# Filler matmuls in the tensor engine's tail, meant to keep its clock up between the dense phases

A Trainium2 kernel in raw Bass, reviewed for correctness before it was run.

## The reference

~~~python
import numpy as np
import jax
import jax.numpy as jnp
def _softmax(x, axis=-1):
    return jax.nn.softmax(x, axis=axis)
def _gelu(x):
    return jax.nn.gelu(x, approximate=True)
def _silu(x):
    return jax.nn.silu(x)
def _sigmoid(x):
    return jax.nn.sigmoid(x)
def _layernorm(x, axis=-1, eps=1e-05):
    m = jnp.mean(x, axis=axis, keepdims=True)
    v = jnp.var(x, axis=axis, keepdims=True)
    return (x - m) / jnp.sqrt(v + eps)
def _scatter_add(tgt, idx, src, axis=0):
    return tgt.at[idx].add(src)
def _segment_sum(src, seg, n):
    return jax.ops.segment_sum(src, seg, n)
kernel_name = 'mk_seq_postln_d1_jaxref_r8_e10f01'
def setup_inputs(seed: int=0):
    np.random.seed(seed)
    _w = jnp.asarray
    def _L0_attn_setup():
        import jax, jax.numpy as jnp
        import numpy as np
        EMBED_DIM = 128
        NUM_HEADS = 16
        HEAD_DIM = EMBED_DIM // NUM_HEADS
        WL_CHANNELS = 16
        BATCH = 1
        SEQ = 128
        KERR = 2.7e-18 * 1000000.0
        SCALE = 1.0 / np.sqrt(HEAD_DIM)
        W_INIT = 0.02
        key = jax.random.key(seed)
        ks = jax.random.split(key, 7)
        x = jax.random.normal(ks[0], (BATCH, SEQ, EMBED_DIM), dtype=jnp.float32)
        Wq = jax.random.normal(ks[1], (EMBED_DIM, EMBED_DIM), dtype=jnp.float32) * W_INIT
        Wk = jax.random.normal(ks[2], (EMBED_DIM, EMBED_DIM), dtype=jnp.float32) * W_INIT
        Wv = jax.random.normal(ks[3], (EMBED_DIM, EMBED_DIM), dtype=jnp.float32) * W_INIT
        Wo = jax.random.normal(ks[4], (EMBED_DIM, EMBED_DIM), dtype=jnp.float32) * W_INIT
        bq = jnp.zeros((EMBED_DIM,), jnp.float32)
        bk = jnp.zeros((EMBED_DIM,), jnp.float32)
        bv = jnp.zeros((EMBED_DIM,), jnp.float32)
        bo = jnp.zeros((EMBED_DIM,), jnp.float32)
        phase_modulators = jax.random.normal(ks[5], (WL_CHANNELS, NUM_HEADS), dtype=jnp.float32)
        interference_weights = jnp.ones((WL_CHANNELS,), jnp.float32)
        return {'x': x, 'Wq': Wq, 'bq': bq, 'Wk': Wk, 'bk': bk, 'Wv': Wv, 'bv': bv, 'Wo': Wo, 'bo': bo, 'phase_modulators': phase_modulators, 'interference_weights': interference_weights}
    _L0_attn_in = _L0_attn_setup()
    def _L0_ffn_setup():
        import jax, jax.numpy as jnp
        import numpy as np
        EPS = 1e-05
        def _ln(x, g, b):
            mu = jnp.mean(x, axis=-1, keepdims=True)
            var = jnp.mean(jnp.square(x - mu), axis=-1, keepdims=True)
            return (x - mu) * jax.lax.rsqrt(var + EPS) * g + b
        def _forward(x, index_b, index_t, sw1, sb1, sw2, sb2, sw3, sb3, s_ln_g, s_ln_b, sg_w, sg_b, eg_w, eg_b, exp_bias, ew1, eb1, ew2, eb2, ew3, eb3, sel_ln_g, sel_ln_b):
            x1 = jnp.einsum('btd,hd->bth', x, sw1) + sb1
            x2 = jnp.einsum('btd,hd->bth', x, sw2) + sb2
            sh = _ln(jax.nn.silu(x1) * x2, s_ln_g, s_ln_b)
            shared_out = jnp.einsum('bth,dh->btd', sh, sw3) + sb3
            x_moe = x[index_b, index_t]
            shared_scores = jax.nn.sigmoid(x_moe @ sg_w.T + sg_b)
            expert_scores = jax.nn.sigmoid(x_moe @ eg_w.T + eg_b)
            top1_idx = jnp.argmax(expert_scores + exp_bias, axis=-1)
            top1_score = jnp.take_along_axis(expert_scores, top1_idx[:, None], axis=-1)
            weights = jax.nn.softmax(jnp.concatenate([shared_scores, top1_score], axis=-1), axis=-1)
            shared_w, expert_w = (weights[:, 0], weights[:, 1])
            shared_moe_out = shared_out[index_b, index_t] * shared_w[:, None]
            h1 = jnp.einsum('md,ehd->meh', x_moe, ew1) + eb1
            h2 = jnp.einsum('md,ehd->meh', x_moe, ew2) + eb2
            z = _ln(jax.nn.silu(h1) * h2, sel_ln_g, sel_ln_b)
            out_all = jnp.einsum('meh,edh->med', z, ew3) + eb3
            expert_out = jnp.take_along_axis(out_all, top1_idx[:, None, None], axis=1)[:, 0]
            expert_moe_out = expert_out * expert_w[:, None]
            final_out = shared_out.at[index_b, index_t].set(shared_moe_out + expert_moe_out)
            return final_out
        B, T, D, E, H, M = (2, 256, 128, 8, 64, 256)
        key = jax.random.key(seed)
        ks = jax.random.split(key, 24)
        s = 0.02
        inp = {}
        inp['x'] = jax.random.normal(ks[0], (B, T, D), jnp.float32)
        flat = jnp.arange(M, dtype=jnp.int32) * 2
        inp['index_b'] = flat // T
        inp['index_t'] = flat % T
        inp['sw1'] = jax.random.normal(ks[1], (H, D), jnp.float32) * s
        inp['sb1'] = jnp.zeros((H,), jnp.float32)
        inp['sw2'] = jax.random.normal(ks[2], (H, D), jnp.float32) * s
        inp['sb2'] = jnp.zeros((H,), jnp.float32)
        inp['sw3'] = jax.random.normal(ks[3], (D, H), jnp.float32) * s
        inp['sb3'] = jnp.zeros((D,), jnp.float32)
        inp['s_ln_g'] = jnp.ones((H,), jnp.float32)
        inp['s_ln_b'] = jnp.zeros((H,), jnp.float32)
        inp['sg_w'] = jax.random.normal(ks[4], (1, D), jnp.float32) * s
        inp['sg_b'] = jnp.zeros((1,), jnp.float32)
        inp['eg_w'] = jax.random.normal(ks[5], (E, D), jnp.float32) * s
        inp['eg_b'] = jnp.zeros((E,), jnp.float32)
        inp['exp_bias'] = jnp.zeros((E,), jnp.float32)
        inp['ew1'] = jax.random.normal(ks[6], (E, H, D), jnp.float32) * s
        inp['eb1'] = jnp.zeros((E, H), jnp.float32)
        inp['ew2'] = jax.random.normal(ks[7], (E, H, D), jnp.float32) * s
        inp['eb2'] = jnp.zeros((E, H), jnp.float32)
        inp['ew3'] = jax.random.normal(ks[8], (E, D, H), jnp.float32) * s
        inp['eb3'] = jnp.zeros((E, D), jnp.float32)
        inp['sel_ln_g'] = jnp.ones((H,), jnp.float32)
        inp['sel_ln_b'] = jnp.zeros((H,), jnp.float32)
        return inp
    _L0_ffn_in = _L0_ffn_setup()
    _d = {'L0_attn_x': _L0_attn_in['x'], 'L0_attn_Wq': _L0_attn_in['Wq'], 'L0_attn_bq': _L0_attn_in['bq'], 'L0_attn_Wk': _L0_attn_in['Wk'], 'L0_attn_bk': _L0_attn_in['bk'], 'L0_attn_Wv': _L0_attn_in['Wv'], 'L0_attn_bv': _L0_attn_in['bv'], 'L0_attn_Wo': _L0_attn_in['Wo'], 'L0_attn_bo': _L0_attn_in['bo'], 'L0_attn_phase_modulators': _L0_attn_in['phase_modulators'], 'L0_attn_interference_weights': _L0_attn_in['interference_weights'], 'L0_ffn_index_b': _L0_ffn_in['index_b'], 'L0_ffn_index_t': _L0_ffn_in['index_t'], 'L0_ffn_sw1': _L0_ffn_in['sw1'], 'L0_ffn_sb1': _L0_ffn_in['sb1'], 'L0_ffn_sw2': _L0_ffn_in['sw2'], 'L0_ffn_sb2': _L0_ffn_in['sb2'], 'L0_ffn_sw3': _L0_ffn_in['sw3'], 'L0_ffn_sb3': _L0_ffn_in['sb3'], 'L0_ffn_s_ln_g': _L0_ffn_in['s_ln_g'], 'L0_ffn_s_ln_b': _L0_ffn_in['s_ln_b'], 'L0_ffn_sg_w': _L0_ffn_in['sg_w'], 'L0_ffn_sg_b': _L0_ffn_in['sg_b'], 'L0_ffn_eg_w': _L0_ffn_in['eg_w'], 'L0_ffn_eg_b': _L0_ffn_in['eg_b'], 'L0_ffn_exp_bias': _L0_ffn_in['exp_bias'], 'L0_ffn_ew1': _L0_ffn_in['ew1'], 'L0_ffn_eb1': _L0_ffn_in['eb1'], 'L0_ffn_ew2': _L0_ffn_in['ew2'], 'L0_ffn_eb2': _L0_ffn_in['eb2'], 'L0_ffn_ew3': _L0_ffn_in['ew3'], 'L0_ffn_eb3': _L0_ffn_in['eb3'], 'L0_ffn_sel_ln_g': _L0_ffn_in['sel_ln_g'], 'L0_ffn_sel_ln_b': _L0_ffn_in['sel_ln_b']}
    _x0 = _d['L0_attn_x']
    _d['L0_attn_x'] = jax.random.normal(jax.random.fold_in(jax.random.key(seed), 1), (8, 512, 128), dtype=_x0.dtype)
    del _x0
    return _d
def reference(L0_attn_x, L0_attn_Wq, L0_attn_bq, L0_attn_Wk, L0_attn_bk, L0_attn_Wv, L0_attn_bv, L0_attn_Wo, L0_attn_bo, L0_attn_phase_modulators, L0_attn_interference_weights, L0_ffn_index_b, L0_ffn_index_t, L0_ffn_sw1, L0_ffn_sb1, L0_ffn_sw2, L0_ffn_sb2, L0_ffn_sw3, L0_ffn_sb3, L0_ffn_s_ln_g, L0_ffn_s_ln_b, L0_ffn_sg_w, L0_ffn_sg_b, L0_ffn_eg_w, L0_ffn_eg_b, L0_ffn_exp_bias, L0_ffn_ew1, L0_ffn_eb1, L0_ffn_ew2, L0_ffn_eb2, L0_ffn_ew3, L0_ffn_eb3, L0_ffn_sel_ln_g, L0_ffn_sel_ln_b):
    def _L0_attn_ref(x, Wq, bq, Wk, bk, Wv, bv, Wo, bo, phase_modulators, interference_weights):
        import jax, jax.numpy as jnp
        import numpy as np
        EMBED_DIM = 128
        NUM_HEADS = 16
        HEAD_DIM = EMBED_DIM // NUM_HEADS
        WL_CHANNELS = 16
        BATCH = 1
        SEQ = 128
        KERR = 2.7e-18 * 1000000.0
        SCALE = 1.0 / np.sqrt(HEAD_DIM)
        W_INIT = 0.02
        B, S, E = x.shape
        H, D = (NUM_HEADS, HEAD_DIM)
        def proj(W, b):
            y = jnp.einsum('bse,ef->bsf', x, W) + b
            return y.reshape(B, S, H, D).transpose(0, 2, 1, 3)
        Q = proj(Wq, bq)
        K = proj(Wk, bk)
        V = proj(Wv, bv)
        cos_pm = jnp.cos(phase_modulators)
        def wl_step(acc, wl):
            cpm, iw = wl
            m = cpm[None, :, None, None]
            Qw = Q * m
            Kw = K * m
            scores = jnp.einsum('bhqd,bhkd->bhqk', Qw, Kw) * SCALE
            scores = scores * jnp.cos(KERR * scores * scores)
            attn = jax.nn.softmax(scores, axis=-1)
            out = jnp.einsum('bhqk,bhkd->bhqd', attn, V)
            return (acc + out * iw, None)
        acc0 = jnp.zeros((B, H, S, D), x.dtype)
        acc, _ = jax.lax.scan(wl_step, acc0, (cos_pm, interference_weights))
        combined = acc / WL_CHANNELS
        combined = combined.transpose(0, 2, 1, 3).reshape(B, S, E)
        return jnp.einsum('bse,ef->bsf', combined, Wo) + bo
    def _L0_ffn_ref(x, index_b, index_t, sw1, sb1, sw2, sb2, sw3, sb3, s_ln_g, s_ln_b, sg_w, sg_b, eg_w, eg_b, exp_bias, ew1, eb1, ew2, eb2, ew3, eb3, sel_ln_g, sel_ln_b):
        import jax, jax.numpy as jnp
        import numpy as np
        EPS = 1e-05
        def _ln(x, g, b):
            mu = jnp.mean(x, axis=-1, keepdims=True)
            var = jnp.mean(jnp.square(x - mu), axis=-1, keepdims=True)
            return (x - mu) * jax.lax.rsqrt(var + EPS) * g + b
        def _forward(x, index_b, index_t, sw1, sb1, sw2, sb2, sw3, sb3, s_ln_g, s_ln_b, sg_w, sg_b, eg_w, eg_b, exp_bias, ew1, eb1, ew2, eb2, ew3, eb3, sel_ln_g, sel_ln_b):
            x1 = jnp.einsum('btd,hd->bth', x, sw1) + sb1
            x2 = jnp.einsum('btd,hd->bth', x, sw2) + sb2
            sh = _ln(jax.nn.silu(x1) * x2, s_ln_g, s_ln_b)
            shared_out = jnp.einsum('bth,dh->btd', sh, sw3) + sb3
            x_moe = x[index_b, index_t]
            shared_scores = jax.nn.sigmoid(x_moe @ sg_w.T + sg_b)
            expert_scores = jax.nn.sigmoid(x_moe @ eg_w.T + eg_b)
            top1_idx = jnp.argmax(expert_scores + exp_bias, axis=-1)
            top1_score = jnp.take_along_axis(expert_scores, top1_idx[:, None], axis=-1)
            weights = jax.nn.softmax(jnp.concatenate([shared_scores, top1_score], axis=-1), axis=-1)
            shared_w, expert_w = (weights[:, 0], weights[:, 1])
            shared_moe_out = shared_out[index_b, index_t] * shared_w[:, None]
            h1 = jnp.einsum('md,ehd->meh', x_moe, ew1) + eb1
            h2 = jnp.einsum('md,ehd->meh', x_moe, ew2) + eb2
            z = _ln(jax.nn.silu(h1) * h2, sel_ln_g, sel_ln_b)
            out_all = jnp.einsum('meh,edh->med', z, ew3) + eb3
            expert_out = jnp.take_along_axis(out_all, top1_idx[:, None, None], axis=1)[:, 0]
            expert_moe_out = expert_out * expert_w[:, None]
            final_out = shared_out.at[index_b, index_t].set(shared_moe_out + expert_moe_out)
            return final_out
        return _forward(x, index_b, index_t, sw1, sb1, sw2, sb2, sw3, sb3, s_ln_g, s_ln_b, sg_w, sg_b, eg_w, eg_b, exp_bias, ew1, eb1, ew2, eb2, ew3, eb3, sel_ln_g, sel_ln_b)
    x = L0_attn_x
    x = _layernorm(x + _L0_attn_ref(x, L0_attn_Wq, L0_attn_bq, L0_attn_Wk, L0_attn_bk, L0_attn_Wv, L0_attn_bv, L0_attn_Wo, L0_attn_bo, L0_attn_phase_modulators, L0_attn_interference_weights), axis=-1)
    x = _layernorm(x + _L0_ffn_ref(x, L0_ffn_index_b, L0_ffn_index_t, L0_ffn_sw1, L0_ffn_sb1, L0_ffn_sw2, L0_ffn_sb2, L0_ffn_sw3, L0_ffn_sb3, L0_ffn_s_ln_g, L0_ffn_s_ln_b, L0_ffn_sg_w, L0_ffn_sg_b, L0_ffn_eg_w, L0_ffn_eg_b, L0_ffn_exp_bias, L0_ffn_ew1, L0_ffn_eb1, L0_ffn_ew2, L0_ffn_eb2, L0_ffn_ew3, L0_ffn_eb3, L0_ffn_sel_ln_g, L0_ffn_sel_ln_b), axis=-1)
    return x
_drawn_inputs = setup_inputs
def setup_inputs(seed=0):
    import zlib
    import numpy as np
    out = dict(_drawn_inputs(seed))
    spreads = {'L0_attn_bq': (0.0, 0.8),
     'L0_attn_bk': (0.0, 2.0),
     'L0_attn_bv': (0.0, 0.37),
     'L0_attn_bo': (0.0, 0.1),
     'L0_attn_interference_weights': (1.0, 0.6),
     'L0_ffn_sb1': (0.0, 0.1),
     'L0_ffn_sb2': (0.0, 0.1),
     'L0_ffn_sb3': (0.0, 0.1),
     'L0_ffn_s_ln_g': (1.0, 0.2),
     'L0_ffn_s_ln_b': (0.0, 0.481),
     'L0_ffn_eg_b': (0.0, 0.8),
     'L0_ffn_exp_bias': (0.0, 0.1),
     'L0_ffn_eb1': (0.0, 0.8),
     'L0_ffn_eb2': (0.0, 0.8),
     'L0_ffn_eb3': (0.0, 0.69),
     'L0_ffn_sel_ln_g': (1.0, 0.6),
     'L0_ffn_sel_ln_b': (0.0, 0.8)}
    factors = {'L0_attn_Wq': 8.0,
     'L0_attn_Wk': 8.0,
     'L0_attn_Wv': 8.0,
     'L0_attn_Wo': 2.883,
     'L0_attn_phase_modulators': 8.0,
     'L0_ffn_sg_w': 95.34,
     'L0_ffn_eg_w': 4.593,
     'L0_ffn_ew1': 2.945,
     'L0_ffn_ew2': 2.891,
     'L0_ffn_ew3': 2.697}
    for name, (base, spread) in spreads.items():
        noise = np.random.default_rng([zlib.crc32(name.encode()), seed]).standard_normal(out[name].shape)
        drawn = base * np.exp(spread * noise) if base else spread * noise
        out[name] = jnp.asarray(drawn.astype(out[name].dtype))
    for name, factor in factors.items():
        out[name] = (out[name] * factor).astype(out[name].dtype)
    return out
~~~

## The kernel before

This version passed the check below.

Parts that the change does not touch are left out, as marked.

~~~python
from contextlib import ExitStack
import numpy as np
import concourse.bass as bass
from concourse import mybir
ALU = mybir.AluOpType
ACT = mybir.ActivationFunctionType
AX = mybir.AxisListType
F32 = mybir.dt.float32
F32R = mybir.dt.float32r
I32 = mybir.dt.int32
I16 = mybir.dt.int16
BF16 = mybir.dt.bfloat16
P = 128
B, S, E = 8, 512, 128
H, D = 16, 8
W = 16
HID = 64
EXPERTS = 8
M = 256
NB = 4
NG = B // NB
T = S // P
GT = NB * T
NT = B * T
UNITS = NG * H
L = 32
SCALE = float(1.0 / np.sqrt(D))
EPS = 1e-5
MAGIC = float(1.5 * 2 ** 23)
TWO_PI_PARTS = (6.28125, 0.0019350051879882812, 3.019916050561733e-07)
RSQRT_MAGIC = float(0x5f3759df)
NEWTON_STEPS = 3
SLOTS = 3
W_GROUPS = [(0, 3), (3, 3), (6, 3), (9, 3), (12, 3), (15, 1)]
WA = W - 1
X_COLS = NB * S
SHARED_B = 2
ACT_LAST = T * X_COLS - (NB - SHARED_B) * S
PIECES = T + 1
LOG2_E = float(np.log2(np.e))
LOWEST_Y = -126.0
EXP2_A, EXP2_B, EXP2_C, EXP2_D = 5.5933580, 42.364143, 197.45122, 12068.066
EXP2_ONE = 12068.069
PIECE_OPS = 7
PIECE_LINKS = 5
PIECE_STEPS = {0: (0, 3), 1: (3, 5), 2: (5, 6), 3: (6, 8), 4: (8, 10), 5: (10, 12), 6: (12, 15), 7: (15, 18), 8: (18, 19),
               9: (19, 21), 10: (21, 22), 11: (22, 24), 12: (24, 27), 13: (27, 31), 14: (31, 35)}
PRODUCT_STEPS = {5: 0, 7: 1, 10: 2, 14: 3, WA + 1: 4}
COPY_STEPS = {2: 0, 5: 1, 8: 2, 11: 3, 14: 4, WA + 1: 5}
TURN_STEPS = {4: 0, 7: 1, 10: 2, 13: 3, WA: 4, WA + 2: 5}
LAST_PIECE_STEPS = {0: (0, 3), 1: (3, 5), 2: (5, 7), 3: (7, 10), 4: (10, 12), 5: (12, 15), 6: (15, 18), 7: (18, 20),
                    8: (20, 23), 9: (23, 26), 10: (26, 28), 11: (28, 31), 12: (31, 35)}
LAST_PRODUCT_STEPS = {4: 0, 7: 1, 9: 2, 12: 3, 14: 4}
LAST_COPY_STEPS = {2: 0, 5: 1, 8: 2, 11: 3, 13: 4, 14: 5}
LAST_TURN_STEPS = {4: 0, 7: 1, 10: 2, 13: 3, 14: 4, WA: 5}
NWG = len(W_GROUPS)
GROUP_AT = [0, 1, 2, 3, 5, 4]
FIRST_OF = {w0: g for g, (w0, n) in enumerate(W_GROUPS)}
LAST_OF = {w0 + n - 1: g for g, (w0, n) in enumerate(W_GROUPS)}
SLOT_OF = {w: w - w0 for w0, n in W_GROUPS for w in range(w0, w0 + n)}
# ... lines 61 to 65 left out
R_M = D
R_AUG = D + 1
A = D + 1
VPAD = (SLOTS - 1) * A
LOOP_TILES, LOOP_CHUNKS = 2, GT // 2
TAIL_TILES, TAIL_CHUNKS = 4, GT // 4
HALF = TAIL_CHUNKS // 2
KERR = 2.7e-18 * 1e6
COS_ONE = 2.0 ** -12 / KERR * 0.99
B_LINKS = 5
FFW_LOADS = 15
E_LOADS = 16 * 11
ALL_STORED = 16 * (1 + LOOP_CHUNKS + 2)
MOE_DONE = 6
FF_STEPS = {12: 1, 13: 2, 14: 2.5, 15: 3, 16: 4, 23: 5, 24: 5.5, 25: 5.7, 27: 6, 28: 7, 29: 7.5}
NORMS = 3
EXPERTS_STEP = 8
FF_EXP_STEP = 19
def postln_kernel(nc, a):
    with ExitStack() as ctx:
        def sb(name, shape, dt=F32):
            return ctx.enter_context(nc.sbuf_tensor(name, shape, dt))
        def sem(name):
            return ctx.enter_context(nc.semaphore(name))
        x_group = sb("x_group", [P, NB * S])
        comb = sb("comb", [P, NT, E])
        s_t = sb("s_t", [P, 2, T * NB * S])
# ... lines 93 to 109 left out
        ln_one = sb("ln_one", [P, 1])
        ident = sb("ident", [P, P])
        w_qkv = sb("w_qkv", [P, 3, E])
        b_qkv = sb("b_qkv", [P, 3, H])
# ... lines 114 to 128 left out
        class Chunk:
            WIDTHS = (E, E, E, E, E, HID, HID, 6, 1, 1, 1, 1, 1)
# ... lines 131 to 146 left out
        comb_chunk = loop_chunk.tt
        x_bo = x_group[:].rearrange("p (k e) -> p k e", e=E)
        flat_probs = probs[:].rearrange("p a n -> p (a n)")
        flat_s = s_t[:].rearrange("p a n -> p (a n)")
# ... lines 151 to 154 left out
        MT = M // P
        EC = EXPERTS * HID // P
# ... lines 157 to 168 left out
        G = 1 + EXPERTS
# ... lines 170 to 198 left out
        psum = ctx.enter_context(nc.psum_tensor("psum", [P, 8, S], F32))
# ... lines 200 to 205 left out
        names = ("x_loaded_0 x_loaded_1 x_loaded_2 x_loaded_3 x2_loaded w_staged ffw_copied ffw_shifted qk_projected w_summed_copied sw3_zeroed w_loaded ffw_loaded pm_loaded xg_loaded masks_zeroed b_loaded masks_ready xn_stored "
# ... lines 207 to 211 left out
                 "qa_ready st_done st_copied exp_done pv_done o_copied ot_done rz_done norm_done sum_done comb_done chain "
                 "ffw_turned ffw_ready xr_loaded bo_loaded bo_added xb_done residual_done xb_ready cs_ready x1_ready x1_stored y2_ready out_stored "
                 "ff_pe1 ff_pe2 ff_pe3 ff_pe4 ff_pe6 ff_pe7 ff_dve1 ff_dve3 ff_dve4 ff_dve5 ff_dve6 ff_exp "
                 "x1b_ready stats_ready rstd_chain rstd_ready ln_ready x1_act tt_act piece_ready piece_used piece_chain u_act y2_act").split()
# ... lines 216 to 223 left out
        def tail_bank(stage, c):
            if stage == 6:
                bank = (0, 1, 3, 0)[c]
                return psum[:, bank, c // 3 * (S // 2):(c // 3 + 1) * (S // 2)]
            return psum[:, (0 if stage in (1, 3) else 4) + c, :]
        def one_way(eng):
# ... lines 230 to 240 left out
        C_WAVE = 12
        C_TILE = W * C_WAVE
        C_UNIT = T * C_TILE
        def cos_pe(pe):
            with pe.Fori(0, UNITS) as u:
# ... lines 246 to 248 left out
                for i in range(3):
                    for b in range(NB):
                        last = nc.tensor.matmul(prep[L * b:L * b + L, i, :], w_head[:, 0, i, :],
                                                x_group[:, b * S:(b + 1) * S], start=True, stop=True)
                last.then_inc(s["c_proj"], 1)
                pe.wait_ge(s["c_qkv"], u + 1)
                for qt in range(T):
                    last = nc.tensor.transpose(prep[:, 3, qt * P:(qt + 1) * P], v_t[:, qt * P:(qt + 1) * P], ident[:])
                last.then_inc(s["c_vturned"], 1)
                pe.wait_ge(s["c_v"], u + 1)
                for qt in range(T):
                    n1 = u * T + (qt + 1)
                    for b in range(NB):
                        last = nc.tensor.matmul(prep[:, b, :], q_t[L * b:L * b + D, qt * P:(qt + 1) * P],
                                                k_t[L * b:L * b + D, :], start=True, stop=True)
                    last.then_inc(s["c_scores"], 1)
                    pe.wait_ge(s["c_sum"], n1)
                    for b in range(NB):
                        for kt in range(T):
                            last = nc.tensor.transpose(psum[:, 4 + b, kt * P:(kt + 1) * P],
                                                       wave[4][:, b, kt * P:(kt + 1) * P], ident[:])
                    last.then_inc(s["c_turned"], 1)
                    pe.wait_ge(s["c_copied"], n1)
# ... lines 272 to 289 left out
        def cos_dve(dve):
            with dve.Fori(0, UNITS) as u:
# ... lines 292 to 298 left out
                for qt in range(T):
# ... lines 300 to 303 left out
                    with dve.Fori(0, W) as w:
# ... lines 305 to 318 left out
                        link(nc.vector.tensor_tensor(wave[2], wave[2], wave[0], ALU.mult))
                        nc.vector.tensor_reduce(cos_small[:, 0, :], wave[2], AX.X, ALU.max, negate=True).then_inc(s["c_max"], 1)
                        dve.wait_ge(s["c_exp"], t1)
                        link(nc.vector.reciprocal(cos_small[:, 2, :], cos_small[:, 1, :]))
# ... lines 323 to 342 left out
        def _(sp):
# ... lines 344 to 346 left out
            for i, name in enumerate(("L0_ffn_index_b", "L0_ffn_index_t")):
                sp.dma_start(index[:, i, :], a[name].rearrange("(j p) -> p j", p=P), allow_slow_non_contiguous=True) \
                    .then_inc(s["i_loaded"], 16)
            sp.wait_ge(s["sw3_zeroed"], 1)
# ... lines 351 to 356 left out
            for half in range(2):
                for i, name in enumerate(("L0_ffn_s_ln_g", "L0_ffn_s_ln_b")):
                    sp.dma_start(ln_col[half * HID:(half + 1) * HID, i:i + 1], a[name].rearrange("(h o) -> h o", o=1),
                                 allow_slow_non_contiguous=True).then_inc(s["ffw_loaded"], 16)
            sp.wait_ge(s["x_copied"], NT // 4)
            sp.dma_start(a["x_next"], x_next).then_inc(s["xn_stored"], 16)
            sp.wait_ge(s["xn_stored"], 16)
            fast = one_way(sp)
            with sp.If(fast == 1):
                sp.wait_ge(s["proj_done"], H)
                sp.dma_start(x_group[:], a["x_next"]).then_inc(s["xg_loaded"], 16)
            with sp.Else():
                sp.wait_ge(s["c_proj"], H)
                sp.dma_start(x_group[:], a["x_next"]).then_inc(s["xg_loaded"], 16)
            with sp.Fori(0, LOOP_CHUNKS - 1) as k:
                tile = bass.ds(k * LOOP_TILES, LOOP_TILES)
# ... lines 373 to 410 left out
        def _(pool):
            nc.gpsimd.memset(ident[:], 0.0).then_inc(s["masks_zeroed"], 1)
            nc.gpsimd.memset(minus_half[:], -0.5)
            nc.gpsimd.memset(quarter[:], 0.25)
            nc.gpsimd.memset(one_row[:], 1.0)
            nc.gpsimd.memset(w_head[:], 0.0).then_inc(s["masks_zeroed"], 1)
            pool.wait_ge(s["masks_zeroed"], 2)
            nc.gpsimd.affine_select(out=ident[:], in_=ident[:], compare_op=ALU.not_equal, fill=1.0, base=0,
                                    pattern=[[-1, P]], channel_multiplier=1).then_inc(s["masks_ready"], 1)
            def stage(n, p, done=s["staged"]):
# ... lines 421 to 459 left out
            with pool.If(fast == 1):
# ... lines 461 to 480 left out
                with pool.Fori(H // 2, H - 1) as i:
                    pair_of_units(1, i)
                pair_of_units(1, H - 1, last=True)
            with pool.Else():
                pool.wait_ge(s["st_copied"], T)
# ... lines 486 to 648 left out
        def piece_pe(pe, n, u):
# ... lines 650 to 659 left out
            last.then_inc(s["piece_used"], 1)
        def turn_x(pe, g, b, bank):
            for j in range(T):
                last = nc.tensor.transpose(psum[:, bank, j * P:(j + 1) * P], x_rows[:, g * GT + b * T + j, :], ident[:])
            last.then_inc(s["x_turned"], 1)
        def prep_pe(pe, step, n, p, group, first=False):
            def banks(j):
                return psum[:, 4:8, :] if first and j % 2 else prep
            if step == 1:
# ... lines 669 to 673 left out
                for i in range(3):
                    for b in range(NB):
                        if first and i == 0:
                            pe.wait_ge(s["x_copied"], b + 1)
                        last = nc.tensor.matmul(psum[L * b:L * b + L, 5 if first and i == 2 else i, :], w_head[:, p, i, :],
                                                x_group[:, b * S:(b + 1) * S], start=True, stop=True)
                    if first and i == 1:
                        last.then_inc(s["qk_projected"], 1)
                last.then_inc(s["proj_done"], 1)
                if first:
                    pe.wait_ge(s["ones_ready"], 1)
                    nc.tensor.matmul(psum[:, 7, 0:2 * E], ones, w_sq, start=True, stop=True).then_inc(s["w_summed"], 1)
            if 2 <= step < 2 + T:
                qt = step - 2
# ... lines 688 to 693 left out
                for b in range(NB):
                    last = nc.tensor.matmul(banks(qt)[:, b, :], q_t[L * b:L * b + D, qt * P:(qt + 1) * P],
                                            k_t[L * b:L * b + D, :], start=True, stop=True)
                last.then_inc(s["scores_done"], 1)
            if step == 2 + T:
                pe.wait_ge(s["max_done"], n * T + T - int(first))
                for qt in range(T):
                    nc.tensor.transpose(prep[:, 1, qt * P:(qt + 1) * P], v_t[:, qt * P:(qt + 1) * P], ident[:])
                if first:
                    pe.wait_ge(s["x2_loaded"], 16)
# ... lines 704 to 706 left out
                for qt in range(T):
                    last = nc.tensor.transpose(prep[:, 0, qt * P:(qt + 1) * P], m_pad[:, qt, :], ident[:])
                last.then_inc(s["mrow_done"], 1)
                if first:
                    for b in range(2, NB):
                        turn_x(pe, 1, b, 2 + b)
                    pe.wait_ge(s["ffw_loaded"], 16 * FFW_LOADS)
                    nc.tensor.transpose(psum[:, 6, 0:P], sw12, ident[:])
                    nc.tensor.transpose(psum[:, 6, P:2 * P], sw3[:, 0, :, :].rearrange("p a h -> p (a h)"), ident[:])
                    nc.tensor.transpose(psum[:, 6, 2 * P:3 * P], sw3[:, 1, :, :].rearrange("p a h -> p (a h)"), ident[:]) \
                        .then_inc(s["ffw_turned"], 1)
                    pe.wait_ge(s["ffw_copied"], 1)
                    nc.tensor.matmul(psum[:, 6, 3 * P:4 * P], ln_col[:, 1:2].broadcast_to([P, P]), sw3_t[:, 0, :],
                                     start=True, stop=True).then_inc(s["ffw_shifted"], 1)
            if 4 + T <= step < 4 + 2 * T:
                kt = step - 4 - T
# ... lines 723 to 733 left out
                for b in range(NB):
                    last = nc.tensor.matmul(banks(kt)[:, b, :], k_t[L * b:L * b + R_AUG, kt * P:(kt + 1) * P],
                                            q_t[L * b:L * b + R_AUG, :], start=True, stop=True)
                last.then_inc(s["st_done"], 1)
        def prep_dve(dve, step, n, p, first=False):
# ... lines 739 to 754 left out
            if 2 <= step < 2 + T:
                qt = step - 2
                dve.wait_ge(s["scores_done"], n * T + (qt + 1))
                nc.vector.tensor_reduce(m_pad[:, qt, :].rearrange("p (b l) -> p b l", l=L)[:, :, R_M:R_M + 1],
                                        banks(qt), AX.X, ALU.max, negate=True).then_inc(s["max_done"], 1)
            if step == 2 + T:
                dve.wait_ge(s["mrow_done"], n + 1)
# ... lines 762 to 765 left out
            if 4 + T <= step < 4 + 2 * T:
                kt = step - 4 - T
                dve.wait_ge(s["st_done"], n * T + (kt + 1))
                nc.vector.tensor_copy(s_t[:, p, kt * NB * S:(kt + 1) * NB * S],
                                      banks(kt).rearrange("p b q -> p (b q)")).then_inc(s["st_copied"], 1)
        def tile_of(bank, j, n=E):
            return bank[:, j * E:j * E + n]
        def ff_pe(pe, stage, ch, k, bank, source=None, ready=None, biased=False):
            if stage == 1:
                for j in range(ch.k):
                    last = nc.tensor.transpose(tile_of(bank, j), source[:, j, :], ident[:])
                last.then_inc(s["ff_pe1"], 1)
            if stage == 2:
                pe.wait_ge(s["ff_dve1"], k + 1)
                for j in range(ch.k):
                    last = nc.tensor.matmul(tile_of(bank, j), ch.tt[:, j, :], w_o[:], start=True, stop=True)
                last.then_inc(s["ff_pe2"], 1)
            if stage == 3:
                pe.wait_ge(*(ready or (s["x1_ready"], k + 1)))
                for j in range(ch.k):
                    last = nc.tensor.transpose(tile_of(bank, j), ch.x1[:, j, :], ident[:])
                last.then_inc(s["ff_pe3"], 1)
            if stage == 4:
                pe.wait_ge(*(ready or (s["ff_dve3"], k + 1)))
                for j in range(ch.k):
                    last = nc.tensor.matmul(tile_of(bank, j), ch.tt[:, j, :], sw12_t[:], start=not biased,
                                            stop=not biased or j == ch.k - 1)
                last.then_inc(s["ff_pe4"], 1)
            if stage == 6:
                pe.wait_ge(*(ready or (s["ff_dve5"], k + 1)))
                for j in range(ch.k // 2):
                    last = nc.tensor.transpose(tile_of(bank, j), ch.u[:, 2 * j:2 * j + 2, :].rearrange("p a h -> p (a h)"),
                                               ident[:])
                last.then_inc(s["ff_pe6"], 1)
            if stage == 7:
                pe.wait_ge(s["ff_dve6"], k + 1)
                for j in range(ch.k):
                    last = nc.tensor.matmul(tile_of(bank, j), ch.tt[:, j // 2, :], sw3_t[:, j % 2, :], start=True, stop=True)
                last.then_inc(s["ff_pe7"], 1)
        def silu_times(link, ch):
            nc.vector.tensor_tensor(ch.u, ch.h[:, :, 0:HID], ch.h[:, :, HID:E], ALU.mult)
            link(nc.vector.tensor_scalar(ch.e, ch.e, 1.0, None, ALU.add))
            link(nc.vector.reciprocal(ch.e, ch.e))
            link(nc.vector.tensor_tensor(ch.u, ch.u, ch.e, ALU.mult))
        def tile_stats(ch, src):
            for j in range(ch.k):
                last = nc.vector.bn_stats(ch.stats[:, j, :], src[:, j, :])
            return last
        def rstd_of(link, ch, n, fill=None, fills=0):
            def filled(at):
                return {'fill': fill, 'at': at} if at < fills else {}
            var, y, t = ch.var, ch.rstd, ch.nt
            mean_e, sq_e, mean_o, sq_o = (ch.stats[:, :, i:i + 1] for i in (1, 2, 4, 5))
            nc.vector.tensor_tensor(ch.mean, mean_e, mean_o, ALU.add)
            nc.vector.tensor_tensor(t, mean_e, mean_o, ALU.subtract)
            link(nc.vector.tensor_tensor(var, sq_e, sq_o, ALU.add), **filled(0))
            nc.vector.tensor_scalar(ch.mean, ch.mean, 0.5, None, ALU.mult)
            nc.vector.tensor_scalar(var, var, 1.0 / n, EPS, ALU.mult, ALU.add)
            link(nc.vector.scalar_tensor_tensor(out=y, in0=t, scalar=0.25, in1=t, op0=ALU.mult, op1=ALU.mult), **filled(1))
            link(nc.vector.tensor_tensor(var, var, y, ALU.add), **filled(2))
            link(nc.vector.tensor_scalar(t.bitcast(I32), var.bitcast(I32), 1, None, ALU.logical_shift_right), **filled(3))
            link(nc.vector.tensor_scalar(y.bitcast(I32), t.bitcast(I32), -1.0, RSQRT_MAGIC, ALU.mult, ALU.add), **filled(4))
            for _ in range(NEWTON_STEPS):
                link(nc.vector.scalar_tensor_tensor(out=t, in0=y, scalar=-0.5, in1=y, op0=ALU.mult, op1=ALU.mult))
                link(nc.vector.tensor_tensor(t, t, var, ALU.mult))
                link(nc.vector.scalar_tensor_tensor(out=y, in0=t, scalar=1.5, in1=y, op0=ALU.add, op1=ALU.mult))
        def scaled(ch, src, dst):
            for j in range(ch.k):
                last = nc.vector.tensor_scalar(dst[:, j, :], src[:, j, :], ch.mean[:, j, :], ch.rstd[:, j, :],
                                               ALU.subtract, ALU.mult)
            return last
        def scaled_by_pool(dve, ch, src, dst, k, norm):
            dve.wait_ge(s["rstd_ready"], k * NORMS + norm + 1)
            return scaled(ch, src, dst)
        def ff_dve(dve, stage, ch, k, bank, link):
            src = bank[:, 0:ch.k * E].rearrange("p (k e) -> p k e", e=E)
            if stage == 1:
                dve.wait_ge(s["ff_pe1"], k + 1)
                nc.vector.tensor_copy(ch.tt, src).then_inc(s["ff_dve1"], 1)
            if stage == 2:
                dve.wait_ge(s["ff_pe2"], k + 1)
                dve.wait_ge(s["xb_ready"], k + 1)
                dve.wait_ge(s["x1_stored"], k * 16 + 16)
                dve.wait_ge(s["out_stored"], k * 16 + 16)
                link(nc.vector.tensor_tensor(ch.y, src, ch.xb, ALU.add))
                tile_stats(ch, ch.y).then_inc(s["stats_ready"], 1)
            if stage == 2.5:
                scaled_by_pool(dve, ch, ch.y, ch.x1, k, 0).then_inc(s["x1_ready"], 1)
            if stage == 3:
                dve.wait_ge(s["ff_pe3"], k + 1)
                nc.vector.tensor_copy(ch.tt, src).then_inc(s["ff_dve3"], 1)
            if stage == 4:
                dve.wait_ge(s["ff_pe4"], k + 1)
                nc.vector.tensor_tensor(ch.h, src, rows[:, SB12:SB12 + 1, :].broadcast_to([P, ch.k, E]), ALU.add) \
                    .then_inc(s["ff_dve4"], 1)
            if stage == 5:
                dve.wait_ge(s["ff_exp"], k + 1)
                silu_times(link, ch)
            if stage == 5.5:
                tile_stats(ch, ch.u).then_inc(s["stats_ready"], 1)
            if stage == 5.7:
                scaled_by_pool(dve, ch, ch.u, ch.u, k, 1).then_inc(s["ff_dve5"], 1)
            if stage == 6:
                dve.wait_ge(s["ff_pe6"], k + 1)
                nc.vector.tensor_copy(ch.tt[:, 0:ch.k // 2, :], src[:, 0:ch.k // 2, :]).then_inc(s["ff_dve6"], 1)
            if stage == 7:
                dve.wait_ge(s["ff_pe7"], k + 1)
                dve.wait_ge(s["x1b_ready"], k + 1)
                link(nc.vector.tensor_tensor(ch.xb, src, ch.x1b, ALU.add))
                tile_stats(ch, ch.xb).then_inc(s["stats_ready"], 1)
            if stage == 7.5:
                scaled_by_pool(dve, ch, ch.xb, ch.y, k, 2).then_inc(s["y2_ready"], 1)
        CHUNK_LINKS = 1 + 3 + 1
        STAGES = (1, 2, 2.5, 3, 4, 5, 5.5, 5.7, 6, 7, 7.5)
        def tail_pe(pe):
            def chunk_stage(stage, c, ready=None):
                ch, k, t0 = chunk_of(c)
                ff_pe(pe, stage, ch, k, tail_bank(stage, c), comb[:, t0:t0 + ch.k, :], ready)
            pe.wait_ge(s["comb_done"], UNITS)
            pe.wait_ge(s["y2_ready"], LOOP_CHUNKS + 1)
            for stage in (1, 2):
                for c in range(TAIL_CHUNKS):
                    chunk_stage(stage, c)
            for c in range(TAIL_CHUNKS):
                pe.wait_ge(s["residual_done"], c + 1)
                nc.tensor.matmul(tail_bank(4, c).rearrange("p (k e) -> p k e", e=E), one_row[0:1, :],
                                 rows[0:1, SB12:SB12 + 1, :].broadcast_to([1, TAIL_TILES, E]), start=True, stop=False)
            for c in range(TAIL_CHUNKS):
                chunk_stage(3, c, (s["x1_act"], c - HALF + 1) if c >= HALF else None)
            for c in range(TAIL_CHUNKS):
                ch, k, t0 = chunk_of(c)
                ff_pe(pe, 4, ch, k, tail_bank(4, c), None, (s["tt_act"], c - HALF + 1) if c >= HALF else None, biased=True)
            pe.wait_ge(s["gathered"], 16 * MT)
            for j in range(MT):
                last = nc.tensor.transpose(tile_of(psum[:, 3, :], j), moe.x1[:, j, :], ident[:])
            last.then_inc(s["m_pe"], 1)
            pe.wait_ge(s["ew_ready"], 1)
            pe.wait_ge(s["m_act"], 1)
            gate_bank = psum[:, 3, MT * E:MT * (E + G)]
            nc.tensor.matmul(gate_bank.rearrange("p (j g) -> p j g", g=G), one_row[0:1, :],
                             gate_b[0:1, 0:G].rearrange("p (o g) -> p o g", o=1).broadcast_to([1, MT, G]), start=True, stop=False)
            for j in range(MT):
                last = nc.tensor.matmul(gate_bank[:, j * G:(j + 1) * G], moe.tt[:, j, :], gate_t, start=False, stop=(j == MT - 1))
            last.then_inc(s["m_pe"], 1)
            for j in range(MT):
                nc.tensor.matmul(tile_of(psum[:, 2, :], j), moe.tt[:, j, :], sw12_t[:], start=True, stop=True)
            for i in range(2):
                for j in range(MT):
                    pe.wait_ge(s["ff_dve4"], LOOP_CHUNKS + 2 * i + j + 1)
                    last = nc.tensor.matmul(psum[:, 4 + 2 * i + j, :], moe.tt[:, j, :],
                                            ew_t[:, i * EC:(i + 1) * EC, :].rearrange("p c d -> p (c d)"), start=True, stop=True)
            last.then_inc(s["m_pe"], 1)
            for c in range(TAIL_CHUNKS):
                if c == 2:
                    pe.wait_ge(s["m_act"], 2)
                if c == 3:
                    pe.wait_ge(s["ff_dve6"], LOOP_CHUNKS + 1)
                chunk_stage(6, c, (s["u_act"], c - HALF + 1) if c >= HALF else None)
            pe.wait_ge(s["m_dve"], 1)
            for c in range(TAIL_CHUNKS):
                chunk_stage(7, c)
            experts_turn_pe(pe)
            experts_down_pe(pe)
        def residual_dve(dve):
            dve.wait_ge(s["bo_loaded"], 16)
            nc.vector.tensor_tensor(x_bo, x_bo, rows[:, BO:BO + 1, :].broadcast_to([P, GT, E]), ALU.add).then_inc(s["bo_added"], 1)
        def experts_memory_dve():
            nc.vector.memset(ew_t[:, 3 * EC, :], 0.0).then_inc(s["e_zeroed"], 1)
            nc.vector.memset(zx, 0.0)
        def experts_weights_dve(dve):
            dve.wait_ge(s["ew_turned"], 1)
            for i in range(3):
                nc.vector.tensor_copy(ew_t[:, i * EC:(i + 1) * EC, :].rearrange("p c d -> p (c d)"), psum[:, i, :])
            nc.vector.tensor_copy(gate_t, psum[:, 3, 0:G]).then_inc(s["ew_ready"], 1)
        def experts_weights_pe(pe):
            pe.wait_ge(s["e_loaded"], E_LOADS)
            for i in range(3):
                for c in range(EC):
                    nc.tensor.transpose(tile_of(psum[:, i, :], c), ew[:, i, c, :], ident[:])
            nc.tensor.transpose(psum[:, 3, 0:G], gate_rows[0:G, :], ident[0:G, 0:G]).then_inc(s["ew_turned"], 1)
        def experts_turn_pe(pe):
            pe.wait_ge(s["m_dve"], 4)
            nc.tensor.transpose(tile_of(psum[:, 2, :], 0), moe.u[:, 0:MT, :].rearrange("p a h -> p (a h)"), ident[:])
            for j in range(MT):
                for c in range(EC):
                    nc.tensor.transpose(tile_of(psum[:, j, :], c), zx[:, j, c, :], ident[:])
                last = nc.tensor.transpose(tile_of(psum[:, 2, :], 1 + j), zx[:, j, EC, :], ident[:])
            last.then_inc(s["m_pe"], 1)
        def experts_down_pe(pe):
            pe.wait_ge(s["m_dve"], 5)
            for j in range(MT):
                nc.tensor.matmul(tile_of(psum[:, 3, :], j), moe.tt[:, 0, :], sw3_t[:, j, :], start=True, stop=True)
            for j in range(MT):
                for c in range(EC + 1):
                    last = nc.tensor.matmul(tile_of(psum[:, 3, :], MT + j), zx_t[:, j, c, :], ew_t[:, 2 * EC + c, :],
                                            start=(c == 0), stop=(c == EC))
            last.then_inc(s["m_pe"], 1)
        def wide(ap, n):
            return ap.broadcast_to([P, MT, n])
        def two(bank):
            return bank[:, 0:MT * E].rearrange("p (j e) -> p j e", e=E)
        mask = chosen.rearrange("p j (e o) -> p j e o", o=1).broadcast_to([P, MT, EXPERTS, HID])
        def experts_hidden_dve(dve, link):
            def by_expert(ap):
                return ap.rearrange("p j (e h) -> p j e h", h=HID)
            dve.wait_ge(s["m_act"], 2)
            scores = gates[:, :, 1:G]
            link(nc.vector.tensor_tensor(biased, scores, wide(gate_b[:, G:G + EXPERTS].rearrange("p (o g) -> p o g", o=1), EXPERTS),
                                         ALU.add))
            link(nc.vector.tensor_reduce(best, biased, AX.X, ALU.max))
            link(nc.vector.tensor_tensor(chosen, biased, best.broadcast_to([P, MT, EXPERTS]), ALU.is_ge))
            link(nc.vector.tensor_tensor(chosen, chosen, wide(order[:].rearrange("p (o g) -> p o g", o=1), EXPERTS), ALU.mult))
            link(nc.vector.tensor_reduce(best, chosen, AX.X, ALU.max))
            link(nc.vector.tensor_tensor(chosen, chosen, best.broadcast_to([P, MT, EXPERTS]), ALU.is_equal))
            dve.wait_ge(s["m_pe"], 3)
            nc.vector.tensor_tensor(moe.h[:, 0:MT, :], two(psum[:, 2, :]), wide(rows[:, SB12:SB12 + 1, :], E), ALU.add)
            for i in range(2):
                last = nc.vector.tensor_tensor(hx[:, i, :, :], psum[:, 4 + 2 * i:6 + 2 * i, :],
                                               wide(eb12[:, i:i + 1, :], EXPERTS * HID), ALU.add)
            last.then_inc(s["m_dve"], 1)
            dve.wait_ge(s["m_dve"], 1)
            for i in range(2):
                last = nc.vector.tensor_tensor(by_expert(hx[:, i, :, :]), by_expert(hx[:, i, :, :]), mask, ALU.mult)
            link(last)
            for n in (EXPERTS // 2, EXPERTS // 4):
                link(nc.vector.tensor_tensor(hx[:, :, :, 0:n * HID], hx[:, :, :, 0:n * HID], hx[:, :, :, n * HID:2 * n * HID], ALU.add))
            nc.vector.tensor_tensor(moe.h[:, MT:2 * MT, :].rearrange("p j (i h) -> p i j h", h=HID), hx[:, :, :, 0:HID],
                                    hx[:, :, :, HID:2 * HID], ALU.add).then_inc(s["m_dve"], 1)
            link(nc.vector.tensor_tensor(biased, scores, chosen, ALU.mult))
            nc.vector.tensor_copy(pair[:, :, 0:1], gates[:, :, 0:1])
            link(nc.vector.tensor_reduce(pair[:, :, 1:2], biased, AX.X, ALU.add))
            link(nc.vector.tensor_reduce(best, pair, AX.X, ALU.max))
            nc.vector.tensor_tensor(pair, pair, best.broadcast_to([P, MT, 2]), ALU.subtract).then_inc(s["m_dve"], 1)
            dve.wait_ge(s["m_dve"], 2)
            link(nc.vector.tensor_tensor(moe.u, moe.h[:, :, 0:HID], moe.h[:, :, HID:E], ALU.mult))
            dve.wait_ge(s["m_act"], 3)
            link(nc.vector.tensor_tensor(moe.u, moe.u, moe.e, ALU.mult))
        def experts_down_dve(dve, link, rest_piece, rest_out):
            for j in range(MT):
                nc.vector.tensor_tensor(zx[:, j, 0:EC, :].rearrange("p c (e h) -> p (c e) h", h=HID), mask[:, j, :, :],
                                        moe.u[:, MT + j:MT + j + 1, :].broadcast_to([P, EXPERTS, HID]), ALU.mult)
            nc.vector.tensor_copy(zx[:, :, EC, 0:EXPERTS], chosen).then_inc(s["m_dve"], 1)
            rest_piece(4)
            rest_piece(5)
            dve.wait_ge(s["m_act"], 4)
            link(nc.vector.tensor_reduce(best, pair, AX.X, ALU.add))
            link(nc.vector.reciprocal(best, best))
            link(nc.vector.tensor_tensor(pair, pair, best.broadcast_to([P, MT, 2]), ALU.mult))
            dve.wait_ge(s["m_pe"], 4)
            nc.vector.tensor_copy(moe.tt[:, 0, :], psum[:, 2, 0:P])
            nc.vector.tensor_copy(zx_t[:, :, EC, :], psum[:, 2, P:(1 + MT) * P].rearrange("p (j e) -> p j e", e=P))
            for j in range(MT):
                last = nc.vector.tensor_copy(zx_t[:, j, 0:EC, :].rearrange("p c n -> p (c n)"), psum[:, j, :])
# ... lines 1019 to 1031 left out
        def tail_dve(dve):
# ... lines 1033 to 1036 left out
            def shifts(ch):
                nc.vector.scalar_tensor_tensor(out=ch.shift, in0=ch.mean, scalar=-1.0, in1=ch.rstd,
                                               op0=ALU.mult, op1=ALU.mult).then_inc(s["ln_ready"], 1)
            dve.wait_ge(s["bo_added"], 1)
            for c, (ch, k) in enumerate(chunks):
                dve.wait_ge(s["ff_pe2"], k + 1)
# ... lines 1043 to 1105 left out
        def _(pe):
# ... lines 1107 to 1110 left out
            for step in range(W):
                prep_pe(pe, step, 0, 0, 0, first=True)
            fast = one_way(pe)
            with pe.If(fast == 1):
                def turn_products(v, at):
# ... lines 1116 to 1118 left out
                    for qt in range(T):
                        last = nc.tensor.transpose(psum[:, 6, qt * P:(qt + 1) * P],
                                                   o_sb[:, at % 2, qt * P:(qt + 1) * P], ident[:])
                    last.then_inc(s["ot_done"], 1)
                for u in range(UNITS):
# ... lines 1124 to 1170 left out
        def _(dve):
# ... lines 1172 to 1196 left out
            nc.vector.scalar_tensor_tensor(out=pm[:, 2, :], in0=pm[:, 0, :], scalar=-1.0, in1=pm[:, 0, :],
                                           op0=ALU.mult, op1=ALU.max).then_inc(s["c2_step"], 1)
            by_batch = ident[:].rearrange("p (b l) -> p b l", l=L)
            dve.wait_ge(s["masks_ready"], 1)
            link = Linked(dve, s["b_step"], 0)
# ... lines 1202 to 1204 left out
            for b in range(NB):
                dve.wait_ge(s["x_turned"], b + 1)
                nc.vector.tensor_copy(x_group[:, b * S:(b + 1) * S], psum[:, NB + b, :]).then_inc(s["x_copied"], 1)
            dve.wait_ge(s["b_loaded"], 16 * 3)
            by_dim = row_dim.rearrange("p (i o d) -> p i o d", i=1, o=1).broadcast_to([P, 3, H, D])
# ... lines 1210 to 1230 left out
            for step in range(W):
                if step == 2 + T:
                    bound_of_scores()
                    dve.wait_ge(s["c2_step"], 7)
                    nc.vector.tensor_scalar(c2_last[:], c2[:, WA - 1:W, :], LOG2_E, None, ALU.mult).then_inc(s["piece_used"], 1)
                prep_dve(dve, step, 0, 0, first=True)
                if step == 3:
                    dve.wait_ge(s["x_squared"], 1)
# ... lines 1239 to 1332 left out
_INS = ['L0_attn_x', 'L0_attn_Wq', 'L0_attn_bq', 'L0_attn_Wk', 'L0_attn_bk', 'L0_attn_Wv', 'L0_attn_bv', 'L0_attn_Wo',
# ... lines 1334 to 1337 left out
_OUT = (8, 512, 128)
def kernel(**inputs):
# ... lines 1340 to 1345 left out
    for name in _INS:
        x = _np.ascontiguousarray(inputs[name])
        arrays[f"in_{name}_dram"] = x
        args[name] = nc.dram_tensor(f"in_{name}_dram", x.shape, _mybir.dt.from_np(x.dtype), kind="ExternalInput").ap()
    args["x1"] = nc.dram_tensor("x1_dram", (4096, 128), _mybir.dt.float32, kind="Internal").ap()
    args["x_next"] = nc.dram_tensor("x_next_dram", (128, 2048), _mybir.dt.float32, kind="Internal").ap()
    args["out"] = nc.dram_tensor("out_0_dram", _OUT, _mybir.dt.float32, kind="ExternalOutput").ap()
# ... lines 1353 to 1356 left out
~~~

## The change

The tail of the kernel leaves the tensor engine idle while it waits for the gathered MoE rows and for the expert hidden layer, and an idle array falls back to its slow clock. The change adds a helper, `keep_warm`, that issues full 128x128x512 matmuls of `ident` against `x_group` into a PSUM bank whose contents are no longer needed. It is called in three places: before the wait on `gathered`, before the expert transposes, and before the expert down projection. The products are never read, so the results should not change.

~~~diff
--- before.py
+++ after.py
@@ -876,8 +876,11 @@
             if stage == 7.5:
                 scaled_by_pool(dve, ch, ch.xb, ch.y, k, 2).then_inc(s["y2_ready"], 1)
         CHUNK_LINKS = 1 + 3 + 1
         STAGES = (1, 2, 2.5, 3, 4, 5, 5.5, 5.7, 6, 7, 7.5)
+        def keep_warm(bank, n):
+            for _ in range(n):
+                nc.tensor.matmul(psum[:, bank, :], ident[:], x_group[:, 0:S], start=True, stop=True)
         def tail_pe(pe):
             def chunk_stage(stage, c, ready=None):
                 ch, k, t0 = chunk_of(c)
                 ff_pe(pe, stage, ch, k, tail_bank(stage, c), comb[:, t0:t0 + ch.k, :], ready)
@@ -894,8 +897,10 @@
                 chunk_stage(3, c, (s["x1_act"], c - HALF + 1) if c >= HALF else None)
             for c in range(TAIL_CHUNKS):
                 ch, k, t0 = chunk_of(c)
                 ff_pe(pe, 4, ch, k, tail_bank(4, c), None, (s["tt_act"], c - HALF + 1) if c >= HALF else None, biased=True)
+            pe.wait_ge(s["bo_added"], 1)
+            keep_warm(1, 5)
             pe.wait_ge(s["gathered"], 16 * MT)
             for j in range(MT):
                 last = nc.tensor.transpose(tile_of(psum[:, 3, :], j), moe.x1[:, j, :], ident[:])
             last.then_inc(s["m_pe"], 1)
@@ -923,9 +928,11 @@
                 chunk_stage(6, c, (s["u_act"], c - HALF + 1) if c >= HALF else None)
             pe.wait_ge(s["m_dve"], 1)
             for c in range(TAIL_CHUNKS):
                 chunk_stage(7, c)
+            keep_warm(0, 8)
             experts_turn_pe(pe)
+            keep_warm(3, 1)
             experts_down_pe(pe)
         def residual_dve(dve):
             dve.wait_ge(s["bo_loaded"], 16)
             nc.vector.tensor_tensor(x_bo, x_bo, rows[:, BO:BO + 1, :].broadcast_to([P, GT, E]), ALU.add).then_inc(s["bo_added"], 1)
~~~

## The check

The check is the build for the chip, then a run in the instruction-level simulator with its race detector on. The run must end, and the outputs must be finite and agree with the reference within bounds. The ways it can end:

A. it passes
B. a data race: two accesses to the same memory (SBUF, PSUM or DRAM) that nothing orders, a PSUM bank conflict among them
C. a semaphore race: a wait that different increments can meet, or an increment or clear that is not ordered with a wait and can change what the wait sees
D. deadlock or hang: instructions wait on each other for ever, whether the build finds the cycle, the simulator stops, or the run times out
E. NaN or inf turns up in an output or on the way
F. wrong values: finite, but they differ from the reference by more than the check allows
G. a read of memory that was never written or still holds another tile's data, or an access out of bounds
H. the build refuses the kernel: no space, an operand or instruction that the hardware rules do not allow, or a check of the builder such as low-precision accumulation
I. the chip stops the program with an error

## The review, before the run

The fillers add PE writes to banks 1, 0 and 3 and PE reads of `ident` and `x_group[:, 0:S]`. They also add one wait and no increment. The risks are a bank that another engine is still reading, an `x_group` that is written again, and an accumulation group left open in a filled bank.

**Bank 1, `keep_warm(1, 5)`.** By `tail_bank`, stage 3 of chunk c writes bank c, so bank 1 holds the transposed x1 of chunk 1. Its reader is the DVE copy that increments `ff_dve3`. Stage 4 for c = 1 has `ready` None, so PE has already waited for `ff_dve3` >= LOOP_CHUNKS + 2 = 10. Chunks 2 and 3 use banks 2 and 3 and are covered by `tt_act`. The next use of bank 1 is stage 6 of chunk 1, written by PE itself in program order. Its reader waits on `ff_pe6`, incremented after the fillers. Safe.

**Bank 0, `keep_warm(0, 8)`.** Stage 6 puts chunk 0 in the first half of bank 0 and chunk 3 in the second. Stage 7 waits `ff_dve6` >= k + 1 for each chunk, ending at LOOP_CHUNKS + 4 = 12, so both halves have been copied out. The fillers precede the `m_dve` >= 4 wait in `experts_turn_pe`, but do not need it. The hidden-layer reads still running concern bank 2 and banks 4 to 7, in `psum[:, 2, :]` and `psum[:, 4 + 2 * i:6 + 2 * i, :]`. The later zx transposes into bank 0 follow on PE. Safe.

**Bank 3, `keep_warm(3, 1)`.** The earlier contents are the moe.x1 transposes, the gate scores in columns 256 to 273, and stage 6 of chunk 2. The transposes are covered by `m_act` >= 1. The gates are covered by the `m_act` >= 2 wait at c == 2, and chunk 2 by its stage 7 wait. After `m_pe` reaches 4, DVE reads banks 2, 0 and 1, not 3. `experts_down_pe` then overwrites bank 3 with `start=True`, and its reader needs the later `m_pe` increment. Safe.

The Trainium skill, "PSUM — Partial Sum Buffer", says two engines on one bank and quadrant collide even at different columns. The checks above therefore cover whole banks.

**Accumulation state.** The same page says a starting matmul clears the written-bits of its whole bank. No group is open in a filled bank. The biased stage 4 group sits in banks 4 to 7 and closes at its last j. The gate group in bank 3 closes at `stop=(j == MT - 1)`, and the down groups start afterwards.

**`x_group`.** It is reloaded with residual rows, then `residual_dve` adds `bo` in place and increments `bo_added`. The new `pe.wait_ge(s["bo_added"], 1)` orders that write before the first filler. `residual_done`, already awaited, comes from DVE after DVE's own `bo_added` wait. The filler columns are chunk 0's residual rows, finite and fully written.

This is the place that deserves the least trust: the omitted tail lines must not write `x_group` again. A tail chunk whose `xb` were a slice of `x_bo` would be written in stage 7, while `keep_warm(0, 8)` reads it. The `Chunk` class lists its own widths, which argues for separate storage. With attention finished, `s_t` and `probs` also leave room. No visible line writes `x_bo` after `residual_dve`.

**Semaphores and progress.** The only new wait is on a value `tail_dve` itself needs before PE can pass `residual_done`, so no cycle arises. The fillers increment nothing, so `m_pe` and `ff_pe*` counts are unchanged.

**Operands.** The fillers use a stationary [128, 128] and a moving [128, 512], all fp32, into one 2 KiB bank. The projections already use a 512-column fp32 moving operand, so the build has no new form to refuse. `ident` is constant after start-up.

**Numerics.** No filler result is read, so the outputs are unchanged.

Chances: A 0.88, B 0.07, C 0.01, D 0.01, E 0.005, F 0.01, G 0.005, H 0.005, I 0.005.

Forecast: A.

## The result

The version passed the check. It also gave the right result on a Trainium2 chip.

## An earlier try

An earlier version of this change failed with a data race:

~~~text
PsumBankConflict: PSUM bank conflict (core 0): DVE READ(psum) and the earlier PE WRITE(psum) both use PSUM bank 7, partitions 0-31, and nothing orders them: the earlier instruction is PE instruction #10890 and engine DVE is only synchronized with PE instructions through #10889. Two engines may not access one 2048-byte PSUM bank within the same 32-partition quadrant at the same time, reads included and whether or not their bytes overlap (here partitions 0-127 on PE and 0-127 on DVE): the bank is one single-ported RAM per partition and the hardware does not arbitrate. On trn2 the NEFF runs to completion and NRT reports TRAINIUM_NC_ERROR_TYPE_PSUM_COLLISION (NRT_EXEC_COMPLETED_WITH_ERR, code 1004), a colliding read can return corrupted data and a colliding Activation or DVE write is mostly dropped; measured for every pairing of a PE write, an Activation read or write and a DVE read or write in one block, clean across quadrants and across banks. Order the two with a semaphore wait, or put them on different banks. (neuron-cc's scheduler fences such pairs, in a pass concourse does not run; Tile serializes the accesses to each PSUM bank.)
[cut]
~~~

From that version to this one:

~~~diff
--- before.py
+++ after.py
@@ -925,19 +925,19 @@
                     pe.wait_ge(s["m_act"], 2)
                 if c == 3:
                     pe.wait_ge(s["ff_dve6"], LOOP_CHUNKS + 1)
                 chunk_stage(6, c, (s["u_act"], c - HALF + 1) if c >= HALF else None)
             pe.wait_ge(s["m_dve"], 1)
             for c in range(TAIL_CHUNKS):
                 chunk_stage(7, c)
             keep_warm(0, 8)
             experts_turn_pe(pe)
-            keep_warm(7, 1)
+            keep_warm(3, 1)
             experts_down_pe(pe)
         def residual_dve(dve):
             dve.wait_ge(s["bo_loaded"], 16)
             nc.vector.tensor_tensor(x_bo, x_bo, rows[:, BO:BO + 1, :].broadcast_to([P, GT, E]), ALU.add).then_inc(s["bo_added"], 1)
         def experts_memory_dve():
             nc.vector.memset(ew_t[:, 3 * EC, :], 0.0).then_inc(s["e_zeroed"], 1)
             nc.vector.memset(zx, 0.0)
         def experts_weights_dve(dve):
             dve.wait_ge(s["ew_turned"], 1)
~~~

## Which parts matter

Each of these was run through the same check:

- the change without its part at lines 898 to 898 (from `pe.wait_ge(s["gathered"], 16 * MT)`) of the kernel before: passed the check
- the change without its part at lines 927 to 928 (from `experts_turn_pe(pe)`) of the kernel before: passed the check

## Why

For the fillers to be harmless, at least two things must hold. No other engine may still be using the bank a filler overwrites or have its contents yet to read, and the operands `ident` and `x_group[:, 0:S]` must not be written meanwhile. Nothing reads a filler's product.

**Bank 3, `keep_warm(3, 1)`.** This is the place the earlier try decides. That try differed only in using bank 7 here, and it failed with a PSUM bank conflict. `tail_bank` puts stage 7 of chunk 3 in bank 4 + 3 = 7. PE announces that result with `ff_pe7`, and no wait shown on PE before the filler covers DVE's read of it.

The message says DVE was synchronized with PE only through #10889, while the conflicting write was #10890. That fits the last transpose in `experts_turn_pe`, which raises `m_pe` to 4, followed at once by the filler. PE's next wait, `pe.wait_ge(s["m_dve"], 5)`, stands in `experts_down_pe`, after the filler. The DVE read that collided is not named. The stage 7 sum of chunk 3 is the likely one, because the hidden-layer reads of bank 7 ended before `m_dve` reached 1, which PE waits for.

In bank 3 the old contents have all been released by then:
- The gate scores are released by `pe.wait_ge(s["m_act"], 2)` at c == 2. The kernel before already relied on that wait to write stage 6 of chunk 2 into the bank.
- Chunk 2 is released by its stage 7 wait, `pe.wait_ge(s["ff_dve6"], k + 1)`.
- The next contents are PE's own matmuls in `experts_down_pe`, which follow in program order and open with `start=True`.

A filler into bank 3 placed after `experts_down_pe`, with no further wait, could have met the read of the expert sums, and one placed between its matmuls would have overwritten the sums already there (not run).

**Bank 0, `keep_warm(0, 8)`.** Stage 6 packs chunk 0 and chunk 3 into this bank. The stage 7 loop waits `ff_dve6` for every chunk, up to 8 + 4 = 12, and the fillers come after the loop. Had they stood before the loop, they could have overwritten chunk 3 before it was copied out (not run).

**Bank 1, `keep_warm(1, 5)`.** Stage 4 of chunk 1 has no `ready`, so PE has waited `ff_dve3` to 10, which is DVE's copy of that bank. Stage 6 of chunk 1 later refills it on PE.

**Accumulation.** The Trainium skill, "PSUM — Partial Sum Buffer", says a starting matmul clears the written-bits of its whole bank in the quadrants it writes, which for a filler is all four. The biased stage 4 groups lie in banks 4 to 7, outside every filler. The gate group in bank 3 closes at `stop=(j == MT - 1)`, well before the filler there.

**`x_group`.** `residual_dve` adds `bo` in place and raises `bo_added`. The new `pe.wait_ge(s["bo_added"], 1)` orders that write before the first filler. The run without the first insertion drops this wait and the five fillers, yet still issues `keep_warm(0, 8)` and `keep_warm(3, 1)`, and it passes. So for those two, other waits already order the read of `x_group`. No later write of `x_group` raced with them.

**Not settled.** No run removes the `bo_added` wait while keeping `keep_warm(1, 5)`, so the runs do not show whether that wait is needed. Both runs with one part left out pass, so neither part is needed for correct values. Nothing shown measures whether the fillers save time.

## On a chip

This version also gave the right result on a Trainium2 chip, so one right result on the chip stands beside the simulator's pass. Whether the fillers keep the array at its fast clock is left open: the Trainium skill, "TensorE: Matmul & The Clock Gate", ties that clock to recent activity, but no timing of this kernel is shown.

## The review in hindsight

The forecast was right. What decided it was tracing each filled bank as a whole to its last reader. For bank 3 that was the `m_act` wait, the stage 7 `ff_dve6` wait, and the finding that DVE reads "banks 2, 0 and 1, not 3" in the lines shown. The earlier try shows that this choice of bank was a sensitive point, and that DVE also reads bank 7 with no wait that orders it after a filler there, a read the review's list did not have.

Three steps were loose, none with consequences:
- "The hidden-layer reads still running concern bank 2 and banks 4 to 7" is wrong at that place. `pe.wait_ge(s["m_dve"], 1)` before the stage 7 loop already ends those reads. What can still be running in banks 4 to 7 is DVE's read of the stage 7 sums.
- That `residual_done` "comes from DVE" was stated as fact, although its increment is in lines left out.
- The copies of banks 0 to 3 in `experts_weights_dve` were not closed, although `ew_ready` is awaited only after the first filler. PE's own tail stage 1 already rewrote those banks in the version that passed.

The review named a later write of `x_group` as the weakest place. The runs show no such race.

## What to carry to other kernels

When a dummy matmul is inserted, treat its output bank as a real write. Find the last access of any other engine to the whole bank, read or write, and the wait on the tensor engine, earlier in its program, that proves the access has finished. Check too that the next access of another engine to that bank waits for the tensor engine at a point after the dummy matmul. A semaphore with which the tensor engine announces a result does not show that the result has been read; the earlier try put its filler into such a bank and conflicted. Check the filler's operands for writers as well, and check that no accumulation group is open in the bank it fills.
